# A change to a kernel

A Trainium2 kernel in raw Bass. Each change is traced through the code before it is run; then its result is given, and at the end why.

## The inputs

From the reference program:

~~~python
kernel_name = 'mk_decoder_postln_d2_seqx_r2_0e640f'
~~~

The reference program's inputs, by name, type and shape:

~~~text
x: float32 [8, 100, 512]
ctx_1024: float32 [8, 722, 512]
L0_attn_Wq: float32 [512, 512]
L0_attn_bq: float32 [512]
L0_attn_Wk: float32 [512, 512]
L0_attn_bk: float32 [512]
L0_attn_Wv: float32 [512, 512]
L0_attn_bv: float32 [512]
L0_attn_Wo: float32 [512, 512]
L0_attn_bo: float32 [512]
L0_xattn_WQ: float32 [512, 512]
L0_xattn_WK: float32 [512, 512]
L0_xattn_WV: float32 [512, 512]
L0_ffn_gate_w: float32 [512, 8]
L0_ffn_gate_b: float32 [8]
L0_ffn_w1: float32 [8, 512, 512]
L0_ffn_b1: float32 [8, 512]
L0_ffn_w2: float32 [8, 512, 512]
L0_ffn_b2: float32 [8, 512]
L0_ffn_w3: float32 [8, 512, 512]
L0_ffn_b3: float32 [8, 512]
L1_attn_Wq: float32 [512, 512]
L1_attn_Wk: float32 [512, 512]
L1_attn_Wv: float32 [512, 512]
L1_attn_Wo: float32 [512, 512]
L1_attn_W_down_kv: float32 [512, 128]
L1_attn_W_up_k: float32 [128, 512]
L1_attn_W_up_v: float32 [128, 512]
L1_xattn_Wq: float32 [1024, 512]
L1_xattn_bq: float32 [1024]
L1_xattn_Wk: float32 [1024, 512]
L1_xattn_bk: float32 [1024]
L1_xattn_Wv: float32 [1024, 512]
L1_xattn_bv: float32 [1024]
L1_xattn_Wo: float32 [512, 1024]
L1_xattn_bo: float32 [512]
L1_ffn_kernel: bfloat16 [512, 512]
L1_ffn_input_scale: float32 [1]
L1_ffn_kernel_scale: float32 [1]
L1_ffn_bias: bfloat16 [512]
~~~

## The kernel

This version passes the check below. Parts that the changes do not touch are left out, as marked.

~~~python
from contextlib import ExitStack
import numpy as np
import concourse.bass as bass
from concourse import mybir
ALU = mybir.AluOpType
ACT = mybir.ActivationFunctionType
AX = mybir.AxisListType
F32 = mybir.dt.float32
FR = mybir.dt.float32r
BF16 = mybir.dt.bfloat16
I32 = mybir.dt.int32
U32 = mybir.dt.uint32
P = 128
B, T, D = 8, 100, 512
S = 722
NH, HD = 16, 32
C = D // P
# ... lines 18 to 20 left out
KT = -(-S // P)
LAST = S - (KT - 1) * P
# ... lines 23 to 79 left out
def program(nc, g, out):
    ctx = ExitStack()
    with ctx:
# ... lines 83 to 89 left out
        def sem(name):
            held.append(nc.alloc_semaphore(name=name))
            return held[-1]
# ... lines 93 to 112 left out
        def product_stage(name, jobs, banks=8, first=0, ready=None, sync=None, vector=None):
            filled, hi_done, lo_done = sem(name + "_filled"), sem(name + "_hi"), sem(name + "_lo")
# ... lines 115 to 184 left out
        def split_stage(name, items):
            hi_done, lo_done = sem(name + "_hi"), sem(name + "_lo")
# ... lines 187 to 197 left out
        def landed_first(landed, job):
            emit = job[0]
            def late(pe, view):
                nc.tensor.wait_ge(*landed)
                return emit(pe, view)
            return (late,) + job[1:]
        def fold_stage(name, chunks, a_rows, b_rows, dst, b_pair=None, extras=(), extra_jobs=()):
            where = ExitStack()
            RAW = 3
# ... lines 207 to 209 left out
            landed = [sem(f"{name}_landed{i}") for i in range(RAW)]
            hi_done, lo_done, through, out_hi, out_lo, extra_s = (sem(f"{name}_{s}") for s in (
                "hi", "lo", "through", "out_hi", "out_lo", "extra"))
            both = 1 if b_pair is not None else 2
            with nc.Block() as block:
                @block.sync
                def _(sp):
                    for k in range(chunks):
                        if k >= RAW:
                            sp.wait_ge(through, k - RAW + 1)
                        sp.dma_start(ra[:, k % RAW, :], a_rows(k)).then_inc(landed[k % RAW], 16)
                        if b_pair is None:
                            sp.dma_start(rb[:, k % RAW, :], b_rows(k)).then_inc(landed[k % RAW], 16)
                @block.scalar
                def _(act):
                    for k in range(chunks):
                        s = k % RAW
                        act.wait_ge(landed[s], 16 * both * (k // RAW + 1))
# ... lines 228 to 275 left out
        def issue_stage(name, groups):
            landed = [nc.alloc_semaphore(name=f"{name}{i}") for i in range(len(groups))]
            with nc.Block() as block:
                @block.sync
                def _(sp):
                    for s, loads in zip(landed, groups):
                        for dst, src in loads:
                            sp.dma_start(dst, src).then_inc(s, 16)
            return [(s, 16 * len(loads)) for s, loads in zip(landed, groups)]
        def await_stage(landed):
            with nc.Block() as block:
                @block.sync
                def _(sp):
                    sp.wait_ge(*landed)
        def norm_stage(name, emit, residual, gain=None, turned=True, z=None, plain=None, sync=None,
                       scalar=None, vector=None, side=()):
            made, added, stat, aggr = (sem(f"{name}_{s}") for s in ("made", "added", "stat", "aggr"))
            rooted, normed, turned_s, hi_done, lo_done, side_made, side_hi, side_lo = (
                sem(f"{name}_{s}") for s in ("rooted", "normed", "turned", "hi", "lo", "side", "side_hi", "side_lo"))
# ... lines 295 to 434 left out
        started, cleared = sem("started"), nc.alloc_semaphore(name="rows_cleared")
        rows_dram = nc.dram_tensor("expert_rows", [SPARE + P, XW], F32).ap()
# ... lines 437 to 507 left out
        def attention_stage(name, q, k, v, yT, masked, decay, phase, rows_landed=None, plus=None, sync=None, share_at=None):
# ... lines 509 to 514 left out
            sc = [sem(f"{name}_scores{r}") for r in range(HPC)]
            (clip, faded, red, sub, ex, tp, kept, pv, summed, rc, spread, shared, yn, residual) = (
                sem(f"{name}_{s}") for s in (
# ... lines 518 to 538 left out
            with nc.Block() as block:
# ... lines 540 to 542 left out
                def _(pe):
# ... lines 544 to 559 left out
                    def turn(b, rs):
                        for r in rs:
                            key = ("w", b, r)
                            pe.wait_ge(ex, unit(b, r))
                            ring_free(pe, key)
                            for c in range(C):
                                mm = nc.tensor.transpose(bank(key)[0:T, c * T:(c + 1) * T],
                                                         E_[:, b % 2, r, c, :], ident[0:T, 0:T])
                            mm.then_inc(tp, 1)
# ... lines 569 to 594 left out
                    for b in range(B):
                        for rs in HALVES:
                            if b + 1 < B:
                                scores(b + 1, rs)
                            turn(b, rs)
# ... lines 600 to 667 left out
                def _(act):
# ... lines 669 to 680 left out
                    def keep(key):
                        kind, b, r = key
                        act.wait_ge(tp, at[key] + 1)
                        rows_ = T if kind == "w" else P
                        if kind == "w" and b >= 2 and r == 0:
                            act.wait_ge(summed, b - 1)
                        if kind == "s" and b >= 2:
                            act.wait_ge(yn, b - 1)
                        to = aT[:, b % 2, r, :, :] if kind == "w" else share[:, b % 2, :, :]
                        nc.scalar.activation(to, bank(key)[0:rows_, :].rearrange("p (c t) -> p c t", c=C),
                                             ACT.Identity).then_inc(kept, 1)
                    expo(0, range(HPC))
                    for b in range(B):
                        for rs in HALVES:
                            for r in rs:
                                keep(("w", b, r))
                            if rs is HALVES[-1] and b >= 1:
                                keep(("s", b - 1, 0))
                            if b + 1 < B:
                                expo(b + 1, rs)
                    keep(("s", B - 1, 0))
# ... lines 702 to 713 left out
        def rope_stage():
            made, biased, swapped, t1s, t2s, added = (sem("rope_" + s) for s in (
# ... lines 716 to 718 left out
            masked = sem("mask")
# ... lines 720 to 756 left out
                        nc.gpsimd.tensor_tensor(by_batch(t1[:, n % 2, :]), by_batch(f[:, n % 4, :]),
                                                table(cos_q if jobs[n][3] else cos), ALU.mult).then_inc(t1s, 1)
                @block.sync
                def _(sp):
                    sp.dma_start(bo_rows[:], g["L0_attn_bo"].partition_broadcast(P)).then_inc(bo0_landed, 16)
                @block.vector
                def _(dve):
                    nc.vector.tensor_copy(causal[:], causal_f.unsqueeze(1).to_broadcast([T, C, T])).then_inc(masked, 1)
                    for n, (w, m, h, q) in enumerate(jobs):
                        dve.wait_ge(swapped, n + 1)
                        if n >= 2:
                            dve.wait_ge(added, n - 1)
                        nc.vector.tensor_tensor(by_batch(t2[:, n % 2, :]), by_batch(ps[:, 4 + n % 4, 0:HALF]),
                                                table(sin_q if q else sin), ALU.mult).then_inc(t2s, 1)
                        dve.wait_ge(t2s, n + 1)
                        dve.wait_ge(t1s, n + 1)
                        to = (qf if q else kf)[:, m, h * HALF:(h + 1) * HALF]
                        nc.vector.tensor_tensor(to, t1[:, n % 2, :], t2[:, n % 2, :], ALU.add).then_inc(added, 1)
        rope_stage()
        wst.close()
        att = ExitStack()
        RAWS = 5
        own_raws = [shelf[:, i] for i in range(3)]
        lent_raws = [sb_at(f"ctx_lent{i}", [P, KT, D], xT_at + 4 * C * N * i) for i in range(2)]
        raws = own_raws + lent_raws
        ctx_landed = [[nc.alloc_semaphore(name=f"ctx{l}_landed{i}") for i in range(RAWS)] for l in range(2)]
        def load_context(sp, layer, b):
            whole = (KT - 1) * P
            landed = ctx_landed[layer][b % RAWS]
            sp.dma_start(raws[b % RAWS][:, 0:KT - 1, :],
                         g["ctx_1024"][b, 0:whole, :].rearrange("(j p) d -> p j d", p=P)).then_inc(landed, 16)
            sp.dma_start(raws[b % RAWS][0:LAST, KT - 1, :],
                         g["ctx_1024"][b, whole:S, :]).then_inc(landed, 16)
        def context_ahead(layer, rows):
            def load(sp):
                for b in range(rows):
                    load_context(sp, layer, b)
            return load
        attention_stage("att0", qf, kf, v, yT, True, None, att, bo0_landed, plus=bv_out[:], sync=context_ahead(0, 3))
        att.close()
        lnd = ExitStack()
        raw_q, raw_k, raw_v = (sb(f"x0_raw_{n}", [P, C, D], F32, lnd) for n in "qkv")
        in_fold = [(nc.alloc_semaphore(name=f"in_fold_{n}"), 16) for n in "vqk"]
        def fold_ahead(sp):
            for to, key, landed in ((raw_v, "WV", in_fold[0]), (raw_q, "WQ", in_fold[1]), (raw_k, "WK", in_fold[2])):
                sp.dma_start(to[:], natural(g["L0_xattn_" + key])).then_inc(landed[0], 16)
        norm_stage("norm0", lambda pe, bank, b: emit_products(pe, bank, [
            (yT[:, k, b * T:(b + 1) * T], wo[:, k, :]) for k in range(C)]), x, sync=fold_ahead)
        wv0 = sb_at("x0_wv", [P, C, D], wv_at)
        m0 = Pair(sb_at("x0_m_hi", [P, C, D], wv_at + 4 * C * D, FR), sb_at("x0_m_lo", [P, C, D], xf_at, FR))
        qT = sb_at("x0_qT", [P, C, N], qk_at)
        jobs = [landed_first(in_fold[0], j) if n == 0 else j for n, j in enumerate(turn_weight(raw_v, wv0))]
        for m in range(C):
            job = tile_job([(raw_q[:, k, m * P:(m + 1) * P], raw_k[:, k, :]) for k in range(C)], m0[:, m, :], cols=D)
            if m == 0:
                job = landed_first(in_fold[1], landed_first(in_fold[2], job))
            jobs.append(job)
        product_stage("m0", jobs + project(m0, xT, qT), ready={2 * C: 2 * C})
        lnd.close()
        ph.close()
        free_semaphores()
        def float8_steps(dst, v_, m_):
            return [
                lambda: nc.vector.tensor_scalar(m_.bitcast(I32), v_.bitcast(I32), 0x7F800000, None, ALU.bitwise_and),
                lambda: nc.vector.tensor_scalar(m_, m_, 2.0 ** -6, 1.5 * 2.0 ** 20, ALU.max, ALU.mult),
                lambda: nc.vector.tensor_tensor(v_, v_, m_, ALU.add),
                lambda: nc.vector.tensor_tensor(v_, v_, m_, ALU.subtract),
                lambda: nc.vector.tensor_scalar(m_.bitcast(I32), v_.bitcast(I32), 0x7FFFFFFF, None, ALU.bitwise_and),
                lambda: nc.vector.tensor_scalar(m_, m_, 448.0, 3e38, ALU.is_gt, ALU.mult),
                lambda: nc.vector.scalar_tensor_tensor(dst, m_, 3e38, v_, ALU.mult, ALU.add)]
        RING = 3
# ... lines 828 to 833 stand in the diff
            pn = sb(name + "_pn", [T, 2, S], F32, phase)
            pT = sb(name + "_pT", [P, 2, KT, T], F32, phase)
            st = sb(name + "_st", [T, 2, 4], F32, phase)
            landed = ctx_landed[0]
            (turned, ct_act, ct_dve, scored, peak, less, ex, root, even, turned_p, kept_p, used, a_kept) = (
# ... lines 839 to 844 stand in the diff
            scores_of = lambda: ps[0:T, SB:SB + 2, :].rearrange("q i k -> q (i k)")[:, 0:S]
            def tile_of(b, j):
                return ps[:, (KT * b + j) % RING, :].rearrange("p (c k) -> p c k", c=C)[:, :, 0:keys(j)]
# ... lines 848 to 857 stand in the diff
                        for j in js if b < B else ():
                            n = KT * b + j
                            if j == 0:
                                pe.wait_ge(landed[b % RAWS], 32 * (b // RAWS + 1))
                            if n >= RING:
                                tile_kept(pe, (n - RING) // KT, (n - RING) % KT)
                            for c in range(C):
                                mm = nc.tensor.transpose(ps[:, n % RING, c * P:c * P + keys(j)],
                                                         raw[b % RAWS][0:keys(j), j, c * P:(c + 1) * P],
                                                         ident[0:keys(j), 0:keys(j)])
                            mm.then_inc(turned, 1)
                    def scores(b):
                        tile_kept(pe, b, KT - 2)
                        tile_kept(pe, b, KT - 1)
                        if b >= 1:
                            pe.wait_ge(ex, b)
                        for k0, w in ((0, 512), (512, S - 512)):
                            mm = emit_products(nc.tensor, ps[0:T, SB + k0 // 512, 0:w], [
                                (qT[:, k, b * T:(b + 1) * T], ct[b % 2][:, k, k0:k0 + w]) for k in range(C)])
                        mm.then_inc(scored, 1)
                    def turn_p(b):
                        pe.wait_ge(even, b + 1)
                        if b >= 1:
                            pe.wait_ge(kept_p, 2 * b)
                        for i, rows_, j0, j1 in PARTS:
                            for j in range(j0, j1):
                                mm = nc.tensor.transpose(ps[0:rows_, 5 + i, (j - j0) * T:(j - j0 + 1) * T],
                                                         pn[:, b % 2, j * P:j * P + rows_], ident[0:T, 0:T])
                            mm.then_inc(turned_p, 1)
                    def value(b, c):
                        if c == 0:
                            pe.wait_ge(kept_p, 2 * (b + 1))
                            if b >= 1:
                                pe.wait_ge(a_kept, b)
                        for j in range(KT):
                            mm = nc.tensor.matmul(ps[:, VB, c * T:(c + 1) * T],
                                                  raw[b % RAWS][0:keys(j), j, c * P:(c + 1) * P],
                                                  pT[0:keys(j), b % 2, j, :], start=j == 0, stop=j == KT - 1,
                                                  skip_group_check=True)
                        if c == C - 1:
                            mm.then_inc(used, 1)
                    turn(0, range(KT))
                    scores(0)
                    turn(1, range(KT))
                    turn_p(0)
                    for b in range(B):
                        if b + 1 < B:
                            scores(b + 1)
                        turn(b + 2, (0, 1))
                        value(b, 0)
                        turn(b + 2, (2, 3))
                        value(b, 1)
                        turn(b + 2, (4, 5))
                        value(b, 2)
                        value(b, 3)
                        if b + 1 < B:
                            turn_p(b + 1)
                @block.scalar
                def _(act):
                    def high(b, js):
                        for j in js if b < B else ():
                            if j in BY_DVE:
                                continue
# ... lines 921 to 926 stand in the diff
                        act.wait_ge(less, b + 1)
                        if b >= 2:
                            act.wait_ge(turned_p, 2 * (b - 1))
                            act.wait_ge(root, b - 1)
                        nc.scalar.activation(pn[:, b % 2, :], scores_of(), ACT.Exp, bias=st[:, b % 2, 1:2], scale=scale,
                                             accum_out=st[:, b % 2, 2:3]).then_inc(ex, 1)
                    def keep_p(b):
                        if b >= 2:
                            act.wait_ge(used, b - 1)
                        for i, rows_, j0, j1 in PARTS:
                            act.wait_ge(turned_p, 2 * b + i + 1)
                            nc.scalar.activation(pT[0:rows_, b % 2, j0:j1, :], ps[0:rows_, 5 + i, 0:(j1 - j0) * T].rearrange(
                                "p (j t) -> p j t", t=T), ACT.Identity).then_inc(kept_p, 1)
                    high(0, range(KT))
                    high(1, (0, 1))
                    expo(0)
                    high(1, range(2, KT))
                    keep_p(0)
                    for b in range(B):
                        high(b + 2, (0, 1))
                        if b + 1 < B:
                            expo(b + 1)
                        high(b + 2, range(2, KT))
                        if b + 1 < B:
                            keep_p(b + 1)
                @block.vector
                def _(dve):
                    def low(b, js):
                        for j in js if b < B else ():
                            if j not in BY_DVE:
                                continue
# ... lines 958 to 963 stand in the diff
                        dve.wait_ge(scored, b + 1)
                        nc.vector.tensor_reduce(st[:, b % 2, 0:1], scores_of(), AX.X, ALU.max).then_inc(peak, 1)
                        dve.wait_ge(peak, b + 1)
                        nc.vector.tensor_scalar(st[:, b % 2, 1:2], st[:, b % 2, 0:1], -scale, None,
                                                ALU.mult).then_inc(less, 1)
                    def share(b):
                        dve.wait_ge(ex, b + 1)
                        nc.vector.reciprocal(st[:, b % 2, 3:4], st[:, b % 2, 2:3]).then_inc(root, 1)
                        dve.wait_ge(root, b + 1)
                        nc.vector.tensor_scalar(pn[:, b % 2, :], pn[:, b % 2, :], st[:, b % 2, 3:4], None,
                                                ALU.mult).then_inc(even, 1)
                    def keep_a(b):
                        dve.wait_ge(used, b + 1)
                        nc.vector.tensor_copy(aT_out[:, :, b * T:(b + 1) * T],
                                              ps[:, VB, 0:C * T].rearrange("p (c t) -> p c t", c=C)).then_inc(a_kept, 1)
                    low(0, range(KT))
                    peaks(0)
                    low(1, (0, 1))
                    share(0)
                    low(1, range(2, KT))
                    for b in range(B):
                        if b + 1 < B:
                            peaks(b + 1)
                        low(b + 2, (0, 1))
                        if b + 1 < B:
                            share(b + 1)
                        low(b + 2, range(2, KT))
                        keep_a(b)
        def context_columns(name, qT, aT_out, scale, phase, rowsum, qbk, rows_landed, beside):
            raw = raws
            ct = [sb(f"{name}_ct{i}", [P, C, S], F32, phase) for i in range(2)]
            pk = sb(name + "_pk", [P, 2, KT, T], F32, phase)
            pT = sb(name + "_pT", [P, 2, KT, T], F32, phase)
            one = sb(name + "_one", [P, 1], F32, phase)
            st = sb(name + "_st", [P, 2, 3, KT], F32, phase)
            landed = ctx_landed[1]
            (zeroed, turned, ct_act, ct_dve, scored, shifted, peak, less, ex, sums, root, even, used, summed, counted,
             a_kept, residual) = (sem(f"{name}_{s}") for s in (
                 "zeroed", "turned", "ct_act", "ct_dve", "scored", "shifted", "peak", "less", "exp", "sums", "root", "even",
# ... lines 1003 to 1008 stand in the diff
                return ps[:, (KT * b + j) % RING, :].rearrange("p (c k) -> p c k", c=C)[:, :, 0:keys(j)]
            with nc.Block() as block:
                @block.sync
                def _(sp):
                    for b in range(2, B):
# ... lines 1014 to 1023 stand in the diff
                            if n >= RING:
                                tile_kept(pe, (n - RING) // KT, (n - RING) % KT)
                            for c in range(C):
                                mm = nc.tensor.transpose(ps[:, n % RING, c * P:c * P + keys(j)],
                                                         raw[b % RAWS][0:keys(j), j, c * P:(c + 1) * P],
                                                         ident[0:keys(j), 0:keys(j)])
                            mm.then_inc(turned, 1)
# ... lines 1031 to 1039 stand in the diff
                                                          start=k == 0, stop=k == C - 1, skip_group_check=True)
                            mm.then_inc(scored, 1)
# ... lines 1042 to 1047 stand in the diff
                            mm = nc.tensor.matmul(ps[:, VB, c * T:(c + 1) * T],
                                                  raw[b % RAWS][0:keys(j), j, c * P:(c + 1) * P],
                                                  pT[0:keys(j), b % 2, j, :], start=j == 0, stop=j == KT - 1,
                                                  skip_group_check=True)
                        if c == C - 1:
                            mm.then_inc(used, 1)
                            if b >= 1:
                                pe.wait_ge(counted, b)
                            for j in range(KT):
                                mm = nc.tensor.matmul(ps[0:T, 5, 0:1], pT[0:keys(j), b % 2, j, :], one[0:keys(j), :],
                                                      start=j == 0, stop=j == KT - 1, skip_group_check=True)
                            mm.then_inc(summed, 1)
                    turn(0, range(KT))
                    scores(0)
                    turn(1, range(KT))
# ... lines 1063 to 1084 stand in the diff
                        act.wait_ge(less, b + 1)
                        for j in range(KT):
                            ins = nc.scalar.activation(pk[:, b % 2, j, :], pk[:, b % 2, j, :], ACT.Exp,
                                                       bias=st[:, b % 2, 1, j:j + 1], scale=scale)
                        ins.then_inc(ex, 1)
                    def keep_a(b):
                        act.wait_ge(used, b + 1)
                        nc.scalar.activation(aT_out[:, :, b * T:(b + 1) * T],
                                             ps[:, VB, 0:C * T].rearrange("p (c t) -> p c t", c=C),
                                             ACT.Identity).then_inc(a_kept, 1)
                    keep(0, range(KT))
# ... lines 1096 to 1105 stand in the diff
                    add_bias(rows_landed, residual)
# ... lines 1107 to 1118 stand in the diff
                        for i, rows_, j0, j1 in PARTS:
                            dve.wait_ge(scored, 2 * b + i + 1)
                            if b >= 2 and i == 0:
                                dve.wait_ge(even, b - 1)
                            nc.vector.tensor_tensor(
                                pk[0:rows_, b % 2, j0:j1, :],
                                ps[0:rows_, SB + i, 0:(j1 - j0) * T].rearrange("p (j t) -> p j t", t=T),
                                qbk[0:rows_, b * T:(b + 1) * T].unsqueeze(1).to_broadcast([rows_, j1 - j0, T]),
                                ALU.add).then_inc(shifted, 1)
                        dve.wait_ge(shifted, 2 * (b + 1))
                        nc.vector.tensor_reduce(st[:, b % 2, 0, :], pk[:, b % 2], AX.X, ALU.max).then_inc(peak, 1)
                        dve.wait_ge(peak, b + 1)
                        nc.vector.tensor_scalar(st[:, b % 2, 1, :], st[:, b % 2, 0, :], -scale, None,
                                                ALU.mult).then_inc(less, 1)
                    def share(b):
                        dve.wait_ge(ex, b + 1)
                        if b >= 2:
                            dve.wait_ge(summed, b - 1)
                        nc.vector.tensor_reduce(st[:, b % 2, 0, :], pk[:, b % 2], AX.X, ALU.add).then_inc(sums, 1)
                        dve.wait_ge(sums, b + 1)
                        nc.vector.reciprocal(st[:, b % 2, 2, :], st[:, b % 2, 0, :]).then_inc(root, 1)
                        dve.wait_ge(root, b + 1)
                        nc.vector.tensor_tensor(pT[:, b % 2], pk[:, b % 2],
                                                st[:, b % 2, 2, :].unsqueeze(2).to_broadcast([P, KT, T]),
                                                ALU.mult).then_inc(even, 1)
                    def count(b):
                        dve.wait_ge(summed, b + 1)
                        nc.vector.tensor_copy(rowsum[:, b:b + 1], ps[0:T, 5, 0:1]).then_inc(counted, 1)
                    nc.vector.memset(pk[:, :, KT - 1, :], 0.0).then_inc(zeroed, 1)
                    nc.vector.memset(one[:], 1.0).then_inc(zeroed, 1)
                    dve.wait_ge(zeroed, 2)
                    keep(0, range(KT))
                    shift(0)
                    share(0)
                    keep(1, range(KT))
# ... lines 1154 to 1163 stand in the diff
        st2 = ExitStack()
        context_rows("ctx0", qT, xf, float(D) ** -0.5, st2)
        st2.close()
        qks.close()
        free_semaphores()
        late = ExitStack()
        n1, m1 = (sb_at("x1_" + n, [P, C, D], wv_at + 4 * C * D * i) for i, n in enumerate(("n1", "m1")))
        bvo = sb("x1_bvo", [P, D], F32, late)
        aux, uz, bb = sb("x1_aux", [P, C], F32, late), sb("x1_u", [P, C], F32, late), sb("x1_bb", [P, 1], F32, late)
        decay = sb("decay", [T, T], F32, late)
        turned_at = shelf_at + 4 * OWN * XW
        rk, rv = (sb_at("l1_raw_" + n, [P, C, D], turned_at + 4 * C * D * i) for i, n in enumerate("kv"))
        rq_at = TOP - 4 * C * D
        rq = sb_at("l1_raw_q", [P, C, D], rq_at)
        rd, ru = (sb_at("l1_raw_" + n, [P, C, P], rq_at - 4 * C * P * (i + 1)) for i, n in enumerate(("down", "up_k")))
        rw = bo_rows[:].rearrange("p (c d) -> p c d", c=C)
        pq = Pair(*(sb_at("l1_pq_" + half, [P, C, D], shelf_at + 4 * C * D * i, FR) for i, half in enumerate(("hi", "lo"))))
        pu, pw = (Pair(*(sb_at(f"l1_{n}_{half}", [P, 1, D], turned_at + 4 * D * (C + 2 * i + j), FR)
                         for j, half in enumerate(("hi", "lo")))) for i, n in enumerate(("pu", "pw")))
        chunked = lambda t: Pair(*(h[:, 0, :].rearrange("l (c d) -> l c d", c=C) for h in (t.hi, t.lo)))
        picks_at = rq_at - 4 * 2 * C * P - 4 * C * (HD + P)
        prep_at = picks_at - 4 * C * (D + 2 * LAT)
        sT = sb_at("l1_sT", [P, C, D], prep_at)
        wd = Pair(*(sb_at("l1_wd_" + half, [P, C, LAT], prep_at + 4 * C * (D + LAT * i), FR) for i, half in enumerate(("hi", "lo"))))
        ro = sb_at("l1_ro", [P, C, D], rq_at)
        ph = ExitStack()
        indT = sb("indT", [E, N], FR, ph)
        chosen_tile = sb("chosen_tile", [MT, N], FR, ph)
        Vn = pair("v_natural", [MT, D], ph)
        ff = ExitStack()
        NL = 3
        w_at = nc.sbuf_base
        SLOTS = 6
        w = sb("ffn_w", [P, SLOTS, C, D], F32, ff)
        expert_w = [g[f"L0_ffn_w{i}"].rearrange("e (c p) o -> p e c o", p=P) for i in (1, 2, 3)]
        units = [(t - l, l) for t in range(MT + NL - 1) for l in range(NL) if 0 <= t - l < MT]
        unit_at = {u: n for n, u in enumerate(units)}
        w_landed = [sem(f"ffn_landed{s}") for s in range(SLOTS)]
        def expert_of(sp, i):
            return sp.value_load(table[0:1, 0, i:i + 1], min_val=0, max_val=E - 1)
        def load_unit(sp, n, expert):
            i, l = units[n]
            sp.dma_start(w[:, n % SLOTS, :, :], expert_w[l][:, bass.ds(expert, 1)].rearrange("p a c o -> p (a c) o")
                         ).then_inc(w_landed[n % SLOTS], 16)
        second_at = w_at + 4 * NL * C * D
        wo1 = sb_at("x1_wo", [P, C, 2 * D], xT_at)
        wv1 = sb_at("x1_wv", [P, HC, D], TOP - 4 * HC * D)
        wq1 = sb_at("x1_wq", [P, HC, D], second_at)
        wk1 = (sb_at("x1_wk0", [P, C, D], second_at + 4 * HC * D), sb_at("x1_wk1", [P, C, D], xT_at + 4 * HC * D))
        woT = sb_at("x1_woT", [P, HC, D], turned_at)
        rows3 = sb_at("x1_rows", [3 * HD, D], shelf_at)
        in_wo1, in_wv1, in_wq1, in_wk1, in_decay, in_kv, in_qup = (nc.alloc_semaphore(name="x1_" + n) for n in (
            "in_wo", "in_wv", "in_wq", "in_wk", "in_decay", "in_kv", "in_qup"))
        PER = C * N // XW
        rows_own = sb_at("rows_own", [P, OWN, XW], shelf_at)
        def rows_of_tile(i):
            if i < OWN:
                return rows_own[:, i, :]
            half = xT.hi if i < OWN + PER else xT.lo
            at = (i - OWN) % PER * XW
            return half[:, :, :].rearrange("p c n -> p (c n)")[:, at:at + XW].bitcast(F32)
        places = sb("places", [T, 2, B], U32, ff)
        table = sb("tile_table", [P, 2, MT], I32, ff)
        bsel = sb("tile_bias", [P, C, MT, NL], F32, ff)
        mineT = sb("tile_expert_turned", [E, MT], FR, ff)
        mine = sb("tile_expert", [P, MT, E], F32, ff)
        scattered = sem("rows_scattered")
        gt = ExitStack()
        route = sb("route", [P, 4 * E * E + 2 * E + MT * (2 * E + 1)], F32, gt)
        early32, early = sb("earlier32", [T, T], F32, gt), sb("earlier", [T, T], BF16, gt)
# ... lines 1234 to 1259 left out
        chain, mm_s, lg_s = sem("gate_chain"), sem("gate_mm"), sem("gate_act")
# ... lines 1261 to 1274 left out
        folded, fold_kept = sem("folded"), sem("fold_kept")
        FOLD = ([("turn", c) for c in range(HC)] + [("n1", m) for m in range(C)] + [("rows", 0), ("m1", 0), ("cols", 0), ("bvo", 0)]
# ... lines 1277 to 1279 left out
        gathered = [sem(f"rows_gathered{i}") for i in range(MT)]
# ... lines 1281 to 1283 left out
        with nc.Block() as block:
# ... lines 1285 to 1344 left out
                step(nc.vector.tensor_tensor(square, by(tables["before"], E), across(tiles_of), ALU.mult))
# ... lines 1346 to 1375 left out
            def _(pe):
# ... lines 1377 to 1383 left out
                def fold_one(n):
# ... lines 1385 to 1390 left out
                    if kind == "turn":
# ... lines 1392 to 1424 left out
                fold(*[("turn", c) for c in range(5)])
# ... lines 1426 to 1429 left out
                fold(*[("turn", c) for c in range(5, HC)])
# ... lines 1431 to 1447 left out
            def _(act):
# ... lines 1449 to 1454 left out
                for n, (kind, m) in enumerate(FOLD):
# ... lines 1456 to 1465 left out
                    else:
                        to, src = {"turn": woT, "n1": n1, "m1": m1}[kind][:, m, :], bank
# ... lines 1468 to 1494 left out
        turned, kept, made, h1_kept, h2_kept, gated, gate_col, gate_rows, rows_kept, weighed, counted, v_flip, v_hi, v_lo, by_tile, tile_kept = (
            sem("ffn_" + s) for s in ("turned", "kept", "made", "h1_kept", "h2_kept", "gated", "gate_col", "gate_rows",
                                      "rows_kept", "weighed", "counted", "v_flip", "v_hi", "v_lo", "by_tile", "tile_kept"))
        summed, prep_hi, prep_lo = sem("kv_sum"), sem("prep_hi"), sem("prep_lo")
# ... lines 1499 to 1507 left out
        with nc.Block() as block:
            @block.sync
            def _(sp):
# ... lines 1511 to 1516 left out
                for n in range(NL, len(units)):
# ... lines 1518 to 1524 left out
                    elif more == MT and last:
                        to, src, landed = last.pop(0)
                        sp.dma_start(to if to is rw else to[:], src).then_inc(landed, 16)
# ... lines 1528 to 1530 left out
            def _(pe):
                def turn(i):
                    pe.wait_ge(gathered[i], 16)
                    if i >= 2:
                        pe.wait_ge(kept, i - 1)
                    for c in range(C):
                        mm = nc.tensor.transpose(ps[:, 3 + i % 2, c * P:(c + 1) * P], rows_of_tile(i)[:, c * P:(c + 1) * P],
                                                 ident[:, :])
                    mm.then_inc(turned, 1)
                def spread_gate(i):
# ... lines 1541 to 1543 left out
                    else:
                        pe.wait_ge(tile_kept, 2)
# ... lines 1546 to 1562 left out
                turn(0)
                for n, (i, l) in enumerate(units):
                    if n + 1 < len(units) and units[n + 1][1] == 0:
                        turn(units[n + 1][0])
# ... lines 1567 to 1578 left out
            def _(act):
                def keep(i):
                    act.wait_ge(turned, i + 1)
                    if i >= 2:
                        unit_made(act, i - 2, 0)
                    nc.scalar.activation(xh[:, i % 2, :, :], ps[:, 3 + i % 2, :].rearrange("p (c t) -> p c t", c=C),
                                         ACT.Identity).then_inc(kept, 1)
# ... lines 1586 to 1597 left out
                keep(0)
                for n, (i, l) in enumerate(units):
                    if n + 1 < len(units) and units[n + 1][1] == 0:
                        keep(units[n + 1][0])
# ... lines 1602 to 1616 left out
                    if n == 0:
                        for h in range(2):
                            act.wait_ge(by_tile, h + 1)
                            nc.scalar.activation(chosen_tile[:, h * HALF:(h + 1) * HALF], ps[0:MT, 5 + h, 0:HALF],
                                                 ACT.Identity).then_inc(tile_kept, 1)
# ... lines 1622 to 1701 left out
        fjobs = lambda js, dst: [(e, vw, dst[:, n // 2, n % 2 * HALF:(n % 2 + 1) * HALF], bi, s)
                                 for n, (e, vw, d, bi, s) in enumerate(js)]
# ... lines 1704 to 1725 left out
        halves, ones = sem("m1_halves"), sem("ones1")
# ... lines 1727 to 1751 left out
        k_step = sem("kernel_step")
# ... lines 1753 to 1779 left out
        rounded, scaled_in, step_s, tps, cps, mms, evs, bss, wide, ident_s = (sem("f8_" + s) for s in (
# ... lines 1781 to 1844 left out
        final_norm(nc, sem, ps, x, y32, stats, mv, rstd, minus_half, out)
# ... lines 1846 to 1849 left out
def final_norm(nc, sem, ps, x, y, stats, mv, rstd, minus_half, out):
    stat, aggr, rooted, normed, stored = (sem("last_" + s) for s in ("stat", "aggr", "rooted", "normed", "stored"))
    with nc.Block() as block:
# ... lines 1853 to 1870 left out
        def _(sp):
            for b in range(B):
                sp.wait_ge(normed, b + 1)
                sp.dma_start(out[b], x[0:T, b, :]).then_inc(stored, 16)
            sp.wait_ge(stored, 16 * B)
def kernel(**inputs):
# ... lines 1877 to 1880 left out
    for name, value in list(inputs.items()) + list(constants().items()):
        a = np.ascontiguousarray(value)
        arrays[f"in_{name}_dram"] = a
        args[name] = nc.dram_tensor(f"in_{name}_dram", a.shape, mybir.dt.from_np(a.dtype), kind="ExternalInput").ap()
    o = nc.dram_tensor("out_0_dram", (B, T, D), F32, kind="ExternalOutput").ap()
# ... lines 1886 to 1888 left out
~~~

## The check

Each version is built for the chip and then run in the instruction-level simulator with its race detector on. The run must end, and the outputs must be finite and agree with the reference within bounds. A version can fail by a data race, a semaphore race, a deadlock, NaN or inf, wrong values, a read of memory that it has not written, or a refusal by the build. The simulator fills memory that was never written with NaN and refuses most reads of bytes that still belong to an earlier tile. The race detector takes semaphore waits and drains, with what follows from them, as order. Queue order serves between TensorE's matmuls and transposes, except in the row-tile case below; on another engine it does not order a compute instruction's write after an earlier compute instruction's read, whatever the distance. It also counts as data races, when nothing orders them, two engines on one PSUM bank and 32-partition quadrant, reads included; two matmuls from different row tiles of one tiling mode into one bank and quadrant; and two Pool instructions in which different Q7 cores both read or both write the same 16 partitions, the cores being counted from each operand's start partition. A wait on an engine's compute instruction covers its earlier compute instructions. Most reads of SBUF or PSUM bytes last written under another tensor's name are refused, padding included.

## Change 1, to the kernel above

~~~diff
--- before.py
+++ after.py
@@ -828,6 +828,7 @@
         SB, VB = 3, 7
         keys = lambda j: P if j < KT - 1 else LAST
         PARTS = ((0, P, 0, KT - 1), (1, LAST, KT - 1, KT))
+        turned_rows = nc.dram_tensor("context_turned", [B, P, C, S], F32).ap()
         def context_rows(name, qT, aT_out, scale, phase):
             raw = raws
             ct = [sb(f"{name}_ct{i}", [P, C, S], F32, phase) for i in range(2)]
@@ -839,6 +840,7 @@
                 sem(f"{name}_{s}") for s in (
                     "turned", "ct_act", "ct_dve", "scored", "peak", "less", "exp", "root", "even", "turned_p", "kept_p",
                     "used", "a_kept"))
+            stored = [sem(f"{name}_stored{i}") for i in range(2)]
             BY_DVE = (1, 3, 5)
             def tile_kept(eng, b, j):
                 eng.wait_ge(ct_dve if j in BY_DVE else ct_act, KT // 2 * b + j // 2 + 1)
@@ -848,10 +850,21 @@
             with nc.Block() as block:
                 @block.sync
                 def _(sp):
-                    for b in range(3, B):
-                        if b >= RAWS:
-                            sp.wait_ge(used, b - RAWS + 1)
+                    def store(b):
+                        sp.wait_ge(ct_act, KT // 2 * (b + 1))
+                        sp.wait_ge(ct_dve, KT // 2 * (b + 1))
+                        sp.dma_start(turned_rows[b], ct[b % 2][:, :, :]).then_inc(stored[b % 2], 16)
+                    for b in range(3, RAWS):
                         load_context(sp, 0, b)
+                    store(0)
+                    store(1)
+                    for b in range(B - 2):
+                        if b + RAWS < B:
+                            sp.wait_ge(used, b + 1)
+                            load_context(sp, 0, b + RAWS)
+                        store(b + 2)
+                    for i in range(2):
+                        sp.wait_ge(stored[i], 16 * (B // 2))
                 @block.tensor
                 def _(pe):
                     def turn(b, js):
@@ -921,6 +934,7 @@
                             act.wait_ge(turned, KT * b + j + 1)
                             if b >= 2 and j == 0:
                                 act.wait_ge(scored, b - 1)
+                                act.wait_ge(stored[b % 2], 16 * (b // 2))
                             nc.scalar.activation(ct[b % 2][:, :, j * P:j * P + keys(j)], tile_of(b, j),
                                                  ACT.Identity).then_inc(ct_act, 1)
                     def expo(b):
@@ -958,6 +972,7 @@
                             dve.wait_ge(turned, KT * b + j + 1)
                             if b >= 2 and j == BY_DVE[0]:
                                 dve.wait_ge(scored, b - 1)
+                                dve.wait_ge(stored[b % 2], 16 * (b // 2))
                             nc.vector.tensor_copy(ct[b % 2][:, :, j * P:j * P + keys(j)], tile_of(b, j)
                                                   ).then_inc(ct_dve, 1)
                     def peaks(b):
@@ -1003,6 +1018,8 @@
                  "used", "rowsum", "counted", "a_kept", "residual"))
             BY_DVE = (1, 3, 5)
             HALF_T = KT // 2
+            TURNED = 2
+            came = [sem(f"{name}_turned_row{i}") for i in range(2)]
             def tile_kept(eng, b, j):
                 eng.wait_ge(ct_dve if j in BY_DVE else ct_act, HALF_T * b + j // 2 + 1)
             def tile_of(b, j):
@@ -1014,10 +1031,12 @@
                         if b >= RAWS:
                             sp.wait_ge(used, b - RAWS + 1)
                         load_context(sp, 1, b)
+                        sp.wait_ge(scored, 2 * (b - 1))
+                        sp.dma_start(ct[b % 2][:, :, :], turned_rows[b]).then_inc(came[b % 2], 16)
                 @block.tensor
                 def _(pe):
                     def turn(b, js):
-                        for j in js if b < B else ():
+                        for j in js if b < TURNED else ():
                             n = KT * b + j
                             if j == 0:
                                 pe.wait_ge(landed[b % RAWS], 32 * (b // RAWS + 1))
@@ -1031,9 +1050,12 @@
                     def scores(b):
                         if b >= 1:
                             pe.wait_ge(shifted, 2 * b)
+                        if b >= TURNED:
+                            pe.wait_ge(came[b % 2], 16 * (b // 2))
                         for i, rows_, j0, j1 in PARTS:
                             for j in range(j0, j1):
-                                tile_kept(pe, b, j)
+                                if b < TURNED:
+                                    tile_kept(pe, b, j)
                                 for k in range(C):
                                     mm = nc.tensor.matmul(ps[0:rows_, SB + i, (j - j0) * T:(j - j0 + 1) * T],
                                                           ct[b % 2][:, k, j * P:j * P + rows_], qT[:, k, b * T:(b + 1) * T],
@@ -1042,6 +1064,8 @@
                     def value(b, c):
                         if c == 0:
                             pe.wait_ge(even, b + 1)
+                            if b >= TURNED:
+                                pe.wait_ge(landed[b % RAWS], 32 * (b // RAWS + 1))
                             if b >= 1:
                                 pe.wait_ge(a_kept, b)
                         for j in range(KT):
@@ -1063,22 +1087,15 @@
                     for b in range(B):
                         if b + 1 < B:
                             scores(b + 1)
-                        turn(b + 2, (0, 1))
-                        value(b, 0)
-                        turn(b + 2, (2, 3))
-                        value(b, 1)
-                        turn(b + 2, (4, 5))
-                        value(b, 2)
-                        value(b, 3)
+                        for c in range(C):
+                            value(b, c)
                 @block.scalar
                 def _(act):
                     def keep(b, js):
-                        for j in js if b < B else ():
+                        for j in js:
                             if j in BY_DVE:
                                 continue
                             act.wait_ge(turned, KT * b + j + 1)
-                            if b >= 2 and j == 0:
-                                act.wait_ge(scored, 2 * (b - 1))
                             nc.scalar.activation(ct[b % 2][:, :, j * P:j * P + keys(j)], tile_of(b, j),
                                                  ACT.Identity).then_inc(ct_act, 1)
                     def expo(b):
@@ -1096,10 +1113,8 @@
                     expo(0)
                     keep(1, range(KT))
                     for b in range(B):
-                        keep(b + 2, (0, 2))
                         if b + 1 < B:
                             expo(b + 1)
-                        keep(b + 2, (4,))
                         keep_a(b)
                 @block.gpsimd
                 def _(pool):
@@ -1107,12 +1122,10 @@
                 @block.vector
                 def _(dve):
                     def keep(b, js):
-                        for j in js if b < B else ():
+                        for j in js:
                             if j not in BY_DVE:
                                 continue
                             dve.wait_ge(turned, KT * b + j + 1)
-                            if b >= 2 and j == BY_DVE[0]:
-                                dve.wait_ge(scored, 2 * (b - 1))
                             nc.vector.tensor_copy(ct[b % 2][:, :, j * P:j * P + keys(j)], tile_of(b, j)
                                                   ).then_inc(ct_dve, 1)
                     def shift(b):
@@ -1154,10 +1167,7 @@
                     for b in range(B):
                         if b + 1 < B:
                             shift(b + 1)
-                        keep(b + 2, (1,))
-                        if b + 1 < B:
                             share(b + 1)
-                        keep(b + 2, (3, 5))
                         beside(dve, b)
                         count(b)
         rows_of = lambda w: (lambda k: w[k * P:(k + 1) * P, :])
~~~

### Trace

1. The diff, in order.
 - `turned_rows`: new internal DRAM tensor [8, 128, 4, 722], F32.
 - `context_rows`: `stored[0..1]`, two semaphores.
 - Its sync block: loads of rows 3 and 4, then `store(b)` from `ct[b % 2]` mixed with loads of rows 5 to 7, then final waits.
 - Its `high` and `low`: an extra wait on `stored` before `ct[b % 2]` is rewritten.
 - `context_columns`: `TURNED = 2` and `came[0..1]`. Sync loads `ct[b % 2]` from `turned_rows[b]` for b = 2..7.
 - Its PE: `turn` only for rows 0 and 1, `scores` waits on `came`, `value` waits on `landed`.
 - Its ACT and DVE: keeps for rows 2 and up removed, with their `scored` waits.

2. Shapes and content. KT = 6, keys = 128 five times then 82, total 722 = S. The copies write `ct[b % 2][:, :, j * P:j * P + keys(j)]` on all 128 partitions and all 4 chunks, so a whole-tile store reads no unwritten byte. `turned_rows[b]` is [128, 4, 722] F32, the same as `ct` in both functions. A partition's run is 2888 elements, far from the descriptor limit. There is no cast and no transpose, so an SP DMA is legal. Does layer 1 want the same data? `load_context` reads `g["ctx_1024"]` for either layer, and both functions turn it with p as the feature in the chunk, then c, then key. The values match.

3. `store(b)` against its writers. ACT keeps j = 0, 2, 4 and DVE keeps j = 1, 3, 5, three increments each per row. `sp.wait_ge(ct_act, KT // 2 * (b + 1))` is 3, 6, ..., 24, and `ct_dve` the same. Both are the exact last copy of row b, and each semaphore has a single incrementing engine. The read after write is ordered.

4. Store against the next writer. Row 2 on ACT at j = 0 waits `stored[0]` >= 16 (store 0). Row 3 waits `stored[1]` >= 16, row 4 `stored[0]` >= 32, row 7 `stored[1]` >= 48. DVE waits at j = 1, its first tile of the row, inside `low(b + 2, (0, 1))`. Later tiles on that engine follow the wait. Can a later store's partial increments satisfy an earlier threshold? Store 2 needs ct_act >= 9 and ct_dve >= 9, which needs both engines past `stored[0]` >= 16. Two stores never share a semaphore in flight, as the Trainium skill's DMA page advises. The suspicion closes there.

5. Does the sync queue deadlock in `context_rows`? The order is load 3, load 4, store 0, store 1, then for b = 0: used >= 1, load 5, store 2; b = 1: used >= 2, load 6, store 3; b = 2: used >= 3, load 7, store 4; b = 3, 4, 5: stores 5, 6, 7.
 Stores 0 and 1 need only the prologue copies. PE reaches `turn(1, range(KT))` after `scores(0)`, and row 1's copies come in `high(1, ...)` and `low(1, ...)`, none of which needs a store.
 PE iteration 0 turns row 2. Tile 16 needs tile 13, which is (2,1) on DVE, needing store 0, issued before the `used` wait. used = 1 follows.
 PE iteration 2 turns row 4, whose copies need store 2, issued after used >= 1 and row 2's copies, both from iteration 0.
 Iteration 3 turns row 5: load 5 is issued after used >= 1, its copies need store 3, and that sits behind used >= 2 from iteration 1. Iteration 5 turns row 7: load 7 sits behind used >= 3 and store 3, and its copies need store 5, which waits for row 5's copies from iteration 3. No cycle.

6. Raw slots in layer 0. `sp.wait_ge(used, b + 1)` before row b + 5 is the same threshold as the old b - RAWS + 1 form: row 5 waits 1, row 7 waits 3. Rows 3 and 4 still load without a wait.

7. End of `context_rows`. Each `stored` gets four stores, total 64, and the final wait is 16 * (8 // 2) = 64. So all DRAM writes have landed and all `ct` reads are over before `st2.close()` and `free_semaphores()`. SP itself holds that order, so the later reads of `turned_rows` follow the writes.

8. New loads into layer 1's `ct`. `scores` increments `scored` once per part, twice per row. Before row b SP waits 2 * (b - 1): row 2 waits 2 (scores 0 finished), row 3 waits 4, row 4 waits 6, row 7 waits 12 (scores 5). The last reader of `ct[b % 2]` is row b - 2, so the write after read is covered. The ACT and DVE writes of rows 0 and 1 are covered because `scores` called `tile_kept` for each j first. For row 4 the previous writer is the row 2 DMA, which PE awaited through `came[0]` >= 16 before scores 2.

9. `came` counts. Rows 2, 4, 6 wait 16, 32, 48 on `came[0]`; rows 3, 5, 7 the same on `came[1]`. The row 4 DMA is issued only after scores 2, which had waited for the full 16. Totals are 48 and fully awaited, so no semaphore is left in flight.

10. Cycle check in layer 1. PE order is scores 0, turn 1, then scores(b + 1), value(b). Scores 2 (iteration 1) needs SP past scored >= 2. Scores 5 (iteration 4) needs used >= 1 and scored >= 8, both earlier. Scores 7 (iteration 6) needs used >= 3 and scored >= 12, value 2 and scores 5. Value 7 needs load 7, issued before the ct load that scores 7 already awaited. No wait points forward.

11. Raw reads by `value` without `turn`. The old `landed` wait sat in `turn`. The new one is `pe.wait_ge(landed[b % RAWS], 32 * (b // RAWS + 1))` at c == 0: row 2 waits 32, row 5 waits 64 on slot 0. Load 5 follows used >= 1, so row 0's and row 5's pairs do not mix. Rows 0 and 1 keep the wait in `turn`, and their loads lie in lines left out but untouched.

12. What did the removed ACT and DVE keeps also order? `pk` in `shift(b)` waits `even` >= b - 1. `pT` in `share(b)` waits `summed` >= b - 1. `st` slot 0 is rewritten after `ex`, which follows `less`. Bank 7 uses `a_kept`, bank 5 `counted`, banks 3 and 4 `shifted`. None relied on the keeps. Banks 0 to 2 are last read by row 1's copies, and no later printed line of the stage writes them.

13. DVE and ACT order after removal. DVE runs shift(b + 1), share(b + 1), `beside`, count(b). share(b + 1) waits `summed` >= b, from value(b - 1), whose `counted` wait is count(b - 2). ACT runs expo(b + 1), keep_a(b), with expo needing shift only. Progress holds, and `share` stays under `if b + 1 < B`. The body of `beside` is left out and its call is unchanged.

14. Space. SBUF does not grow. The DRAM tensor is about 11.8 MB. Four semaphores are added in stages with far fewer names than the expert stage, though the live total cannot be formed from the printed lines.

15. Weighing. No fault was found. The riskiest new access is the DMA overwriting `ct[b % 2]` in layer 1, closed by `sp.wait_ge(scored, 2 * (b - 1))` before it and `pe.wait_ge(came[b % 2], 16 * (b // 2))` after it. The forecast is a pass, with a small remainder for the unseen semaphore budget.

Verdict before the run: it passes the check (chance of passing: 90 in 100).

### Result

The version passed the check. It also gave the right result on a Trainium2 chip.

## Why change 1 passed

A near version failed with a semaphore race:

~~~text
SemaphoreRace: The program ends on core 0 but no engine of the core is ordered after these semaphore increments. Wait for each on core 0 before the program ends (a plain Pool drain also waits for Pool's own DMAs):
  semaphore $126 ctx1_landed0: SP (I-10032) (incremented it to 64)
  semaphore $127 ctx1_landed1: SP (I-10037) (incremented it to 64)
  semaphore $128 ctx1_landed2: SP (I-10019) (incremented it to 32), SP (I-10041) (incremented it to 48), SP (I-10042) (incremented it to 64)
  semaphore $129 ctx1_landed3: SP (I-10023) (incremented it to 32)
  semaphore $130 ctx1_landed4: SP (I-10027) (incremented it to 32)
~~~

From that version to this one:

~~~diff
--- before.py
+++ after.py
@@ -1065,4 +1065,6 @@
                         if c == 0:
                             pe.wait_ge(even, b + 1)
+                            if b >= TURNED:
+                                pe.wait_ge(landed[b % RAWS], 32 * (b // RAWS + 1))
                             if b >= 1:
                                 pe.wait_ge(a_kept, b)
~~~

The easiest break is in `context_columns`. The old `turn` held the only printed wait of a reader on `landed`, and `for j in js if b < TURNED else ()` now keeps it for rows 0 and 1 only. Yet `value(b, c)` still reads `raw[b % RAWS]` for all eight rows. The added `pe.wait_ge(landed[b % RAWS], 32 * (b // RAWS + 1))` restores the wait: 32 for rows 2 to 4, 64 for rows 5 to 7.

The near version differs only by that wait. Its message names increments of exactly the rows left unwaited, 2 to 7, though not both increments of every row: `ctx1_landed0` and `ctx1_landed1` at 64 (rows 5 and 6), `ctx1_landed2` at 32, 48 and 64 (rows 2 and 7), `ctx1_landed3` and `ctx1_landed4` at 32 (rows 3 and 4). The rule comes from the message: some engine must be ordered after each of these DMA increments before the program ends. `came` does not help with the increments that the message names: `scores` waits on it in the near version too, and they are still reported. The message does not report that the matmuls of `value` read a row that has not landed.

The reuse of `ct` holds separately: `sp.wait_ge(scored, 2 * (b - 1))` guards the overwrite, the `came` wait the read, and the final waits for 64 on each `stored` the DRAM round trip.

The trace in hindsight. The forecast was right. Step 11 decided it: it saw that the old `landed` wait sat in `turn` and recounted the replacement, the very lines the near version lacks. Steps 4, 7, 8 and 9 close the `ct` and DRAM risks with correct counts. Step 11 took the layer 1 loads of rows 0 and 1 from left-out lines, step 13 left the body of `beside` open, and step 14 could not form the live semaphore total. The passing run settles these three doubts for the check; the chip run gave the right result too.

To carry over. When a stage stops recomputing a tile and loads it instead, list the waits inside the dropped work and check that every remaining reader of the same source buffer still comes behind a wait on that buffer's DMA semaphore, for each row up to the last.
